# A change to a kernel

A Trainium2 kernel in Tile. Each change is traced through the code before it is run; then its result is given, and at the end why.

## The inputs

From the reference program:

~~~python
kernel_name = 'mk_seq_postln_d1_jaxref_r4_f3922a'
_drawn_inputs = setup_inputs
def setup_inputs(seed: int=0):
    np.random.seed(seed)
    _w = jnp.asarray
    def _L0_attn_setup():
        import jax, jax.numpy as jnp
        import numpy as np
        B, SEQ, EMBED, HEADS = (1, 1024, 1024, 16)
        HEAD_DIM = EMBED // HEADS
        ROT = 64
        MASKED_BIAS = -1000000000.0
        def _rotate_every_two(x):
            x1 = x[..., ::2]
            x2 = x[..., 1::2]
            return jnp.stack((-x2, x1), axis=-1).reshape(x.shape)
        def _apply_rope(x, sin, cos):
            sin = jnp.repeat(sin, 2, axis=-1)[None, :, None, :]
            cos = jnp.repeat(cos, 2, axis=-1)[None, :, None, :]
            return x * cos + _rotate_every_two(x) * sin
        key = jax.random.key(seed)
        ks = jax.random.split(key, 5)
        s = 0.02
        return {'hidden_states': jax.random.normal(ks[0], (B, SEQ, EMBED), jnp.float32), 'w_q': jax.random.normal(ks[1], (EMBED, EMBED), jnp.float32) * s, 'w_k': jax.random.normal(ks[2], (EMBED, EMBED), jnp.float32) * s, 'w_v': jax.random.normal(ks[3], (EMBED, EMBED), jnp.float32) * s, 'w_out': jax.random.normal(ks[4], (EMBED, EMBED), jnp.float32) * s}
    _L0_attn_in = _L0_attn_setup()
    def _L0_ffn_setup():
        import jax, jax.numpy as jnp
        import numpy as np
        key = jax.random.key(seed)
        k1, k2, k3 = jax.random.split(key, 3)
        B, S, D_in, D_out = (4, 512, 1024, 1024)
        x = jax.random.normal(k1, (B, S, D_in), dtype=jnp.float32)
        weight = jax.random.randint(k2, (D_out, D_in), -32, 32, dtype=jnp.int32).astype(jnp.int8)
        scales = (jax.random.uniform(k3, (D_out,), dtype=jnp.float32) * 0.002 + 0.0005).astype(jnp.float16)
        return {'x': x, 'weight': weight, 'scales': scales}
    _L0_ffn_in = _L0_ffn_setup()
    _d = {'L0_attn_hidden_states': _L0_attn_in['hidden_states'], 'L0_attn_w_q': _L0_attn_in['w_q'], 'L0_attn_w_k': _L0_attn_in['w_k'], 'L0_attn_w_v': _L0_attn_in['w_v'], 'L0_attn_w_out': _L0_attn_in['w_out'], 'L0_ffn_weight': _L0_ffn_in['weight'], 'L0_ffn_scales': _L0_ffn_in['scales']}
    _x0 = _d['L0_attn_hidden_states']
    _d['L0_attn_hidden_states'] = jax.random.normal(jax.random.fold_in(jax.random.key(seed), 1), (4, 512, 1024), dtype=_x0.dtype)
    del _x0
    return _d
def setup_inputs(seed=0):
    import zlib
    import numpy as np
    out = dict(_drawn_inputs(seed))
    spreads = {}
    factors = {}
    for name, (base, spread) in spreads.items():
        noise = np.random.default_rng([zlib.crc32(name.encode()), seed]).standard_normal(out[name].shape)
        drawn = base * np.exp(spread * noise) if base else spread * noise
        out[name] = jnp.asarray(drawn.astype(out[name].dtype))
    for name, factor in factors.items():
        out[name] = (out[name] * factor).astype(out[name].dtype)
    return out
~~~

## The kernel

This version passes the check below.

~~~python
from contextlib import ExitStack
import concourse.bass as bass
import concourse.tile as tile
from concourse import mybir
from concourse.bass import ts
from concourse.masks import make_identity
from concourse._compat import with_exitstack
FP = mybir.dt.float32
FR = mybir.dt.float32r
HP = mybir.dt.float16
I8 = mybir.dt.int8
I32 = mybir.dt.int32
AF = mybir.ActivationFunctionType
ALU = mybir.AluOpType
AX = mybir.AxisListType
P = 128
B, S, E, H, D = 4, 512, 1024, 16, 64
NC = E // P
NHP = H // 2
NI = S // P
EPS = 1e-5
SCALE = 0.125
MASKED = -1.0e9 * SCALE
KEPT = 3.4028234e38
ORDER = (1, 6, 2, 5, 3, 7, 4)
WEIGHT = {1: "A11", 2: "A12", 3: "S4", 4: "A22", 5: "S1", 6: "S2", 7: "S3"}
RIGHT = {1: "B11", 2: "B21", 3: "B22", 4: "T4", 5: "T1", 6: "T2", 7: "T3"}
@with_exitstack
def attention_ffn_kernel(
    ctx: ExitStack,
    tc: tile.TileContext,
    xT: bass.AP,
    x: bass.AP,
    wq: bass.AP,
    wk: bass.AP,
    wv: bass.AP,
    wo: bass.AP,
    w8: bass.AP,
    scales: bass.AP,
    cos: bass.AP,
    sin: bass.AP,
    out: bass.AP,
):
    nc = tc.nc
    PSUM = bass.MemoryType.PSUM
    ADD, SUB = ALU.add, ALU.subtract
    const = ctx.enter_context(tc.tile_pool(name="const", bufs=1))
    fixed = ctx.enter_context(tc.tile_pool(name="fixed", bufs=1))
    ao = [tc.dram_tile([P, NHP, S], FP, name=f"ao_{b}") for b in range(B)]
    wqk_s = [[tc.dram_tile([P, 4, 512], FP, name=f"ws_{w}_{m}") for m in range(4)] for w in range(2)]
    wo_s = [tc.dram_tile([P, 4, 512], FP, name=f"wos_{c}") for c in range(4)]
    r1 = fixed.tile([P, 60 * 256], FP, name="r1")
    va_sb = [fixed.tile([P, NHP, S], FP, name=f"va_{b}") for b in range(B)]
    def at(kb, inner):
        return r1[:, kb * 256 : kb * 256 + 4 * inner].rearrange("p (c o) -> p c o", c=4)
    def quarter(t, k, n):
        return t[:, 4 * k : 4 * k + 4, 256 * n : 256 * n + 256]
    def right_sums(R, which=(1, 2, 3, 4), engine=nc.vector):
        for n in which:
            a0, a1 = (("B12", "B11"), ("B22", "T1"), ("B22", "B12"), ("B21", "T2"))[n - 1]
            a0, a1 = R[a0], R[a1]
            if n == 3:
                R["T3"] = R["B12"]
            engine.tensor_tensor(R[f"T{n}"], a0, a1, SUB)
    pjp = ctx.enter_context(tc.tile_pool(name="pj", bufs=2, space=PSUM))
    pds = ExitStack()
    pdp = pds.enter_context(tc.tile_pool(name="pd", bufs=3, space=PSUM))
    pe = ExitStack()
    ident = const.tile([P, P], FP, name="ident")
    mask = const.tile([P, P], FP, name="mask")
    cos_sb = const.tile([P, 2, S], FP, name="cos_sb")
    sin_sb = const.tile([P, 2, S], FP, name="sin_sb")
    eps_sb = const.tile([P, 1], FP, name="eps_sb")
    warm = pjp.tile([P, 512], FP, tag="pj", name="warm")
    nc.vector.memset(sin_sb[:, 0, :], 0.0)
    for _ in range(2):
        nc.tensor.matmul(warm, lhsT=sin_sb[:, 0, :P], rhs=sin_sb[:, 0, :], start=True, stop=True)
    with tc.tile_pool(name="xv", bufs=2) as xvp, tc.tile_pool(name="tv", bufs=1) as tvp, tc.tile_pool(
        name="ws", bufs=1
    ) as wsp:
        VA = {"A11": 0, "S2": 8, "A12": 16, "S4": 24, "S1": 32, "S3": 40, "A22": 48}
        VA = {n: at(kb, 512) for n, kb in VA.items()}
        A21 = VA["S3"]
        rights = {}
        def right_v(b):
            t = xvp.tile([P, NC, S], FP, tag="xv", name=f"xv_{b}")
            R = {f"B{k + 1}{n + 1}": quarter(t, k, n) for k in range(2) for n in range(2)}
            for n in (1, 2, 4):
                R[f"T{n}"] = tvp.tile([P, 4, 256], FP, tag=f"t{n}", name=f"tv{n}_{b}")
            rights[b] = R
            return t, R
        t, R = right_v(0)
        for k, blk in ((0, "A11"), (1, "A12")):
            for c in range(4):
                nc.sync.dma_start(out=t[:, 4 * k + c, :256], in_=xT[0, :, 4 * k + c, :256])
                nc.sync.dma_start(out=VA[blk][:, c, :], in_=wv[:, 4 * k + c, :512])
        nc.sync.dma_start(out=t[:, :, 256:], in_=xT[0, :, :, 256:])
        nc.sync.dma_start(out=VA["A22"], in_=wv[:, 4:, 512:])
        nc.sync.dma_start(out=A21, in_=wv[:, :4, 512:])
        right_sums(R)
        def after_start(t):
            nc.vector.tensor_copy(t, VA["S2"][:1, 3, :1])
        for h in range(2):
            h = slice(2 * h, 2 * h + 2)
            nc.vector.tensor_tensor(VA["S1"][:, h, :], A21[:, h, :], VA["A22"][:, h, :], ADD)
            nc.vector.tensor_tensor(VA["S2"][:, h, :], VA["S1"][:, h, :], VA["A11"][:, h, :], SUB)
        for h in range(2):
            h = slice(2 * h, 2 * h + 2)
            nc.vector.tensor_tensor(VA["S3"][:, h, :], VA["A11"][:, h, :], A21[:, h, :], SUB)
            nc.vector.tensor_tensor(VA["S4"][:, h, :], VA["A12"][:, h, :], VA["S2"][:, h, :], SUB)
        make_identity(nc, ident)
        nc.gpsimd.memset(mask, KEPT)
        nc.gpsimd.affine_select(
            out=mask,
            in_=mask,
            pattern=[[-1, P]],
            compare_op=ALU.is_ge,
            fill=MASKED,
            base=0,
            channel_multiplier=1,
        )
        nc.gpsimd.memset(eps_sb, EPS)
        def values_of(b):
            R = rights.pop(b)
            va = va_sb[b]
            def at_va(h, n):
                return va[:, 4 * h : 4 * h + 4, 256 * n : 256 * n + 256].rearrange(
                    "p h (i d) -> p i h d", i=2
                )
            tiles, sums = {}, {}
            for p in (1, 2, 4, 6, 5, 3, 7) if b == 0 else ORDER:
                first = {2: 1}.get(p, p) if b else p
                if first == p:
                    tiles[p] = pdp.tile([P, 2, 512], FP, tag="d", name=f"pv_{b}_{p}")
                ps = tiles[first]
                for i in range(2):
                    for c in range(4):
                        nc.tensor.matmul(
                            ps[:, i, :],
                            lhsT=R[RIGHT[p]][:, c, ts(i, P)],
                            rhs=VA[WEIGHT[p]][:, c, :],
                            start=(first == p and c == 0),
                            stop=(c == 3),
                            skip_group_check=True,
                        )
                ps4 = ps.rearrange("p i (h d) -> p i h d", h=4)
                if p == 1:
                    sums["U"] = tvp.tile([P, 2, 512], FP, tag="u", name=f"vu_{b}")
                    nc.scalar.copy(sums["U"], ps)
                elif p == 2 and b:
                    nc.scalar.copy(at_va(0, 0), ps4)
                elif p == 2:
                    nc.vector.tensor_add(at_va(0, 0), ps4, sums["U"].rearrange("p i (h d) -> p i h d", h=4))
                elif p == 6:
                    nc.vector.tensor_add(sums["U"], ps, sums["U"])
                elif p == 5:
                    sums["V"] = tvp.tile([P, 2, 512], FP, tag="v", name=f"vv_{b}")
                    nc.vector.tensor_add(sums["V"], ps, sums["U"])
                elif p == 3:
                    nc.vector.tensor_add(at_va(0, 1), ps4, sums["V"].rearrange("p i (h d) -> p i h d", h=4))
                elif p == 7:
                    W = sums["W"] = tvp.tile([P, 2, 512], FP, tag="w", name=f"vw_{b}")
                    nc.vector.tensor_add(W, ps, sums["U"])
                    nc.vector.tensor_add(at_va(1, 1), ps4, sums["V"].rearrange("p i (h d) -> p i h d", h=4))
                    if b == 0:
                        nc.vector.tensor_add(
                            at_va(1, 0), at_va(1, 0), W.rearrange("p i (h d) -> p i h d", h=4)
                        )
                elif b == 0:
                    nc.scalar.copy(at_va(1, 0), ps4)
                else:
                    nc.vector.tensor_add(at_va(1, 0), ps4, sums["W"].rearrange("p i (h d) -> p i h d", h=4))
        def weight_sums(name, blocks, dst):
            w = wsp.tile([P, 4, 512], FP, tag="w", name=f"w_{name}")
            if name == "q0":
                for n in range(4):
                    after_start(w[:1, n, :1])
            for n, blk in enumerate(blocks):
                o = w[:, n, :]
                nc.gpsimd.dma_start(out=o.rearrange("p (c o) -> p c o", o=blk.shape[-1]), in_=blk)
            r = wsp.tile([P, 4, 512], FP, tag="s", name=f"s_{name}")
            for n, a0, a1, op in (
                (0, w[:, 2], w[:, 3], ADD),
                (1, r[:, 0], w[:, 0], SUB),
                (2, w[:, 0], w[:, 2], SUB),
                (3, w[:, 1], r[:, 1], SUB),
            ):
                nc.gpsimd.tensor_tensor(r[:, n], a0, a1, op)
            nc.gpsimd.dma_start(out=dst, in_=r)
        with tc.manual_schedule(engines={mybir.EngineType.PE}):
            for b in range(B):
                if b + 1 < B:
                    t, R = right_v(b + 1)
                    if b == 0:
                        for late in (t, cos_sb, sin_sb):
                            after_start(late[:1, 0, :1])
                    nc.sync.dma_start(out=t, in_=xT[b + 1])
                if b == 0:
                    nc.sync.dma_start(out=cos_sb, in_=cos)
                    nc.sync.dma_start(out=sin_sb, in_=sin)
                values_of(b)
                if b + 1 < B:
                    right_sums(R)
                if b < 2:
                    for m in range(2 * b, 2 * b + 2):
                        for k, w in enumerate((wq, wk)):
                            blocks = [w[2 * m + a][:, 4 * e : 4 * e + 4, :] for a in range(2) for e in range(2)]
                            weight_sums(f"{'qk'[k]}{m}", blocks, wqk_s[k][m])
                elif b == 2:
                    for c in range(4):
                        blocks = [
                            wo[:, 4 * e + c : 4 * e + c + 1, ts(a, 512)] for a in range(2) for e in range(2)
                        ]
                        weight_sums(f"o{c}", blocks, wo_s[c])
    late = ctx.enter_context(tc.tile_pool(name="late", bufs=1))
    xp = ctx.enter_context(tc.tile_pool(name="x", bufs=4))
    NG = B * NI // 2
    rows = [(b * NI + i, b * NI + i + NI // 2) for b in range(B) for i in range(NI // 2)]
    OA = {"A11": 0, "S2": 32, "A12": 40, "S1": 16, "S4": 8, "S3": 48, "A22": 24}
    OA = {n: at(kb, 512) for n, kb in OA.items()}
    x_sb, Bs = {}, {}
    lo_o, hi_o = slice(0, 512), slice(512, E)
    oprod = {}
    def load_ao(b):
        t = va_sb[2 * (b % 2)]
        for h in range(2):
            nc.sync.dma_start(out=t[:, 4 * h : 4 * h + 4, :], in_=ao[b][:, 4 * h : 4 * h + 4, :])
        R = {f"B{k + 1}{n + 1}": quarter(t, k, n) for k in range(2) for n in range(2)}
        flat = va_sb[1].rearrange("p h s -> p (h s)")
        for k, n in enumerate((1, 2, 4)):
            R[f"T{n}"] = flat[:, ts(k, 1024)].rearrange("p (c s) -> p c s", c=4)
        Bs[b] = R
    def load_x(g):
        for t in rows[g]:
            x_sb[t] = xp.tile([P, E], FP, tag="x", name=f"x_{t}")
            nc.sync.dma_start(out=x_sb[t], in_=x[ts(t, P), :])
    def load_wo():
        for p in ORDER:
            n = WEIGHT[p]
            if n[0] == "A":
                a, e = int(n[1]) - 1, int(n[2]) - 1
                nc.sync.dma_start(out=OA[n], in_=wo[:, 4 * e : 4 * e + 4, ts(a, 512)])
            else:
                for c in range(4):
                    nc.sync.dma_start(out=OA[n][:, c, :], in_=wo_s[c][:, int(n[1]) - 1, :])
    def out_product(g, p, c, pool, tag):
        b, i = divmod(g, NI // 2)
        first = {2: 1}.get(p, p)
        if first == p and c == 0:
            oprod[g, p] = pool.tile([P, 512], FP, tag=tag, name=f"y_{g}_{p}")
        ps = oprod[g, first]
        nc.tensor.matmul(
            ps,
            lhsT=Bs[b][RIGHT[p]][:, c, ts(i, P)],
            rhs=OA[WEIGHT[p]][:, c, :],
            start=(first == p and c == 0),
            stop=(c == 3),
            skip_group_check=True,
        )
        if c < 3:
            return
        xa, xb = (x_sb[t] for t in rows[g])
        if p == 1:
            oprod[g, "U"] = late.tile([P, 512], FP, tag="u", name=f"u_{g}")
            nc.scalar.copy(oprod[g, "U"], ps)
        elif p == 2:
            nc.vector.tensor_add(xa[:, lo_o], ps, xa[:, lo_o])
        elif p == 6:
            nc.vector.tensor_add(oprod[g, "U"], ps, oprod[g, "U"])
        elif p == 5:
            V = late.tile([P, 512], FP, tag="v", name=f"v_{g}")
            nc.vector.tensor_add(V, ps, oprod[g, "U"])
            nc.gpsimd.tensor_add(xb[:, lo_o], V, xb[:, lo_o])
            nc.gpsimd.tensor_add(xb[:, hi_o], V, xb[:, hi_o])
        elif p == 3:
            nc.vector.tensor_add(xb[:, lo_o], ps, xb[:, lo_o])
        elif p == 7:
            W = late.tile([P, 512], FP, tag="w", name=f"w_{g}")
            nc.vector.tensor_add(W, ps, oprod[g, "U"])
            nc.vector.tensor_add(xb[:, hi_o], ps, xb[:, hi_o])
            nc.gpsimd.tensor_add(xa[:, hi_o], W, xa[:, hi_o])
            norm(xb, f"a{rows[g][1]}")
        elif p == 4:
            nc.vector.tensor_add(xa[:, hi_o], ps, xa[:, hi_o])
            norm(xa, f"a{rows[g][0]}")
    stp = ctx.enter_context(tc.tile_pool(name="st2", bufs=4))
    def norm(r, name, stats=None):
        if stats is None:
            stats = stp.tile([P, 2, 6], FP, tag="stats", name=f"stats_{name}")
            for n in range(2):
                nc.vector.bn_stats(stats[:, n, :], r[:, ts(n, 512)])
        mv = stp.tile([P, 2], FP, tag="mv", name=f"mv_{name}")
        nc.vector.bn_aggr(mv, stats)
        rstd = stp.tile([P, 1], FP, tag="rstd", name=f"rstd_{name}")
        nc.scalar.activation(rstd, mv[:, 1:2], AF.Sqrt, bias=eps_sb)
        nc.vector.reciprocal(rstd, rstd)
        nc.vector.tensor_scalar(r, r, mv[:, 0:1], rstd, ALU.subtract, ALU.mult)
    swap = [p ^ 1 for p in range(32)]
    GROUPS = [((0, 0), (1, P)), ((2, 0),), ((3, 0),)]
    WIDE = (3 * P, 3 * P, 4 * P)
    NB = 13
    with tc.tile_pool(name="rope", bufs=2) as ropep, tc.tile_pool(name="qk", bufs=2) as qkp, tc.tile_pool(
        name="pr", bufs=1
    ) as prp, tc.tile_pool(name="prT", bufs=1) as prTp, tc.tile_pool(name="st", bufs=3) as st1, tc.tile_pool(
        name="ot", bufs=2
    ) as otp:
        units = [(b, hp) for b in range(B) for hp in range(NHP)]
        NU = len(units)
        NS = NU // 2
        qk, prod, rights, weights, held, first = {}, {}, {}, {}, [], []
        XB = {"B11": 0, "B21": 4, "B22": 12, "T1": 16, "T2": 20, "T4": 24}
        XB = {n: at(kb, 256) for n, kb in XB.items()}
        X3 = [at(8, 256), at(28, 256)]
        def load_blocks(b, *names):
            if b not in rights:
                rights[b] = dict(XB)
                rights[b]["B12"] = X3[b % 2]
            for n in names:
                k, j = int(n[1]) - 1, int(n[2]) - 1
                nc.sync.dma_start(out=rights[b][n], in_=quarter(xT[b], k, j))
        def load_su(s):
            b, m = divmod(s, NS // B)
            for j, p in enumerate(ORDER):
                n = WEIGHT[p]
                for k, w in enumerate((wq, wk)):
                    t = at(32 + 4 * j + 2 * k, P)
                    if n[0] == "A":
                        a, e = int(n[1]) - 1, int(n[2]) - 1
                        nc.sync.dma_start(out=t, in_=w[2 * m + a][:, 4 * e : 4 * e + 4, :])
                    else:
                        src = wqk_s[k][m][:, int(n[1]) - 1, :].rearrange("p (c o) -> p c o", c=4)
                        nc.sync.dma_start(out=t, in_=src)
                    weights[k, p] = t
        def rope(u, raw):
            rot = ropep.tile([P, 2, S], FP, tag="rot", name=f"rot_{u}", bufs=1)
            nc.vector.stream_shuffle(rot, raw, swap)
            nc.vector.tensor_mul(rot, rot, sin_sb)
            held.append(lambda: nc.vector.tensor_mul(raw, raw, cos_sb))
            t = qkp.tile([P, 2, S], FP, tag="qk", name=f"qk_{u}")
            held.append(lambda: nc.vector.tensor_add(t, raw, rot))
            qk[u] = t
        def release():
            while held:
                held.pop(0)()
        def qk_product(s, p, k, c):
            b = s // (NS // B)
            group = {2: 1}.get(p, p)
            if group == p and k == 0 and c == 0:
                prod[s, p] = pjp.tile([P, 2, 256], FP, tag="pj", name=f"pq_{s}_{p}")
            ps = prod[s, group]
            nc.tensor.matmul(
                ps[:, k, :],
                lhsT=weights[k, p][:, c, :],
                rhs=rights[b][RIGHT[p]][:, c, :],
                start=(group == p and k == 0 and c == 0),
                stop=(c == 3),
                skip_group_check=True,
            )
            if k == 0 or c < 3:
                return
            ua, ub = 2 * s, 2 * s + 1
            half = [slice(0, 256), slice(256, 512)]
            if p == 1:
                prod[s, "U"] = late.tile([P, 2, 256], FP, tag="u", name=f"qu_{s}")
                nc.scalar.copy(prod[s, "U"], ps)
            elif p == 2:
                prod[s, "a"] = ropep.tile([P, 2, S], FP, tag="raw", name=f"raw_{ua}")
                nc.scalar.copy(prod[s, "a"][:, :, half[0]], ps)
            elif p == 6:
                nc.vector.tensor_add(prod[s, "U"], ps, prod[s, "U"])
            elif p == 5:
                prod[s, "V"] = late.tile([P, 2, 256], FP, tag="v", name=f"qv_{s}")
                nc.vector.tensor_add(prod[s, "V"], ps, prod[s, "U"])
            elif p == 3:
                nc.vector.tensor_add(prod[s, "a"][:, :, half[1]], ps, prod[s, "V"])
                rope(ua, prod[s, "a"])
            elif p == 7:
                prod[s, "b"] = ropep.tile([P, 2, S], FP, tag="raw", name=f"raw_{ub}")
                release()
                W = prod[s, "W"] = late.tile([P, 2, 256], FP, tag="w", name=f"qw_{s}")
                nc.vector.tensor_add(W, ps, prod[s, "U"])
                nc.vector.tensor_add(prod[s, "b"][:, :, half[1]], ps, prod[s, "V"])
            elif p == 4:
                nc.vector.tensor_add(prod[s, "b"][:, :, half[0]], ps, prod[s, "W"])
                if s:
                    rope(ub, prod[s, "b"])
                else:
                    first.append(lambda: rope(ub, prod[s, "b"]))
        def tickets():
            load_blocks(0, "B12", "B11", "B21", "B22")
            right_sums(rights[0], (1, 2, 3, 4))
            refill = {
                6: lambda b: load_blocks(b, "B12", "B11"),
                5: lambda b: load_blocks(b, "B21"),
                7: lambda b: load_blocks(b, "B22"),
                4: lambda b: right_sums(rights[b], (1,)),
            }
            for s in range(NS):
                yield 0, lambda s=s: load_su(s)
                b, m = divmod(s, NS // B)
                for p in ORDER:
                    if m == NS // B - 1 and b + 1 < B and p in refill:
                        yield 0, lambda f=refill[p], b=b: f(b + 1)
                    if m == 0 and b and p in (2, 5):
                        yield 0, lambda b=b, p=p: right_sums(rights[b], (3 if p == 2 else 4,))
                    for k in range(2):
                        if m == NS // B - 1 and b + 1 < B and p == 4 and k == 1:
                            yield 0, lambda b=b: right_sums(rights[b + 1], (2,))
                        for c in range(4):
                            yield 256, lambda s=s, p=p, k=k, c=c: qk_product(s, p, k, c)
            yield 0, load_wo
            for p in ORDER:
                for c in range(4):
                    yield 512, lambda p=p, c=c: out_product(0, p, c, pjp, "pj")
        stream = tickets()
        def take(columns):
            while columns > 0:
                n, f = next(stream, (None, None))
                if n is None:
                    return
                f()
                columns -= n
        probs, prT, stats, s_ps = {}, {}, {}, {}
        def scores(u):
            nmx = st1.tile([P, 2 * NI], FP, tag="nmx", name=f"nmx_{u}")
            den = st1.tile([P, 2 * NI], FP, tag="den", name=f"den_{u}")
            rden = st1.tile([P, 2 * NI], FP, tag="rden", name=f"rden_{u}")
            stats[u] = nmx, den, rden
            t = qk.pop(u)
            for g, blocks in enumerate(GROUPS):
                ps = pdp.tile([P, 2, 512], FP, tag="d", name=f"s_{u}_{g}")
                s_ps[u, g] = ps
                for i, at in blocks:
                    n = (i + 1) * P
                    for j in range(2):
                        rows = slice(j * D, (j + 1) * D)
                        nc.tensor.matmul(
                            ps[:, j, at : at + n],
                            lhsT=t[rows, 0, ts(i, P)],
                            rhs=t[rows, 1, :n],
                            start=True,
                            stop=True,
                        )
        def maxima(u, g):
            nmx, den, rden = stats[u]
            ps = s_ps[u, g]
            for i, at in GROUPS[g]:
                diag = ps[:, :, at + i * P : at + (i + 1) * P]
                nc.vector.tensor_tensor(diag, diag, mask.unsqueeze(1).to_broadcast([P, 2, P]), ALU.min)
            for i, at in GROUPS[g]:
                n = (i + 1) * P
                nc.vector.tensor_reduce(
                    nmx[:, 2 * i : 2 * i + 2], ps[:, :, at : at + n], AX.X, ALU.max, negate=True
                )
        def softmax(u, g):
            nmx, den, rden = stats[u]
            ps = s_ps.pop((u, g))
            blocks = GROUPS[g]
            pr = prp.tile([P, 2, WIDE[g]], FP, tag=f"pr{g}", name=f"pr_{u}_{g}")
            probs[u, g] = pr
            for i, at in blocks:
                n = (i + 1) * P
                for j in range(2):
                    m = 2 * i + j
                    nc.scalar.activation(
                        pr[:, j, at : at + n],
                        ps[:, j, at : at + n],
                        AF.Exp,
                        bias=nmx[:, m : m + 1],
                        accum_out=den[:, m : m + 1],
                    )
            i0, i1 = blocks[0][0], blocks[-1][0] + 1
            nc.vector.reciprocal(rden[:, 2 * i0 : 2 * i1], den[:, 2 * i0 : 2 * i1])
            for i, at in blocks:
                n = (i + 1) * P
                for j in range(2):
                    m = 2 * i + j
                    p = pr[:, j, at : at + n]
                    nc.gpsimd.tensor_scalar(p, p, rden[:, m : m + 1], 1.0, ALU.mult, ALU.mult)
        def transposes(u, g):
            if g == 0:
                prT[u] = prTp.tile([P, 2, NB, P], FP, tag="prT", name=f"prT_{u}")
            pr = probs.pop((u, g))
            ps = pdp.tile([P, 2, 4, P], FP, tag="d", name=f"t_{u}_{g}")
            for j in range(2):
                for i, at in GROUPS[g]:
                    for kb in range(at // P, at // P + i + 1):
                        nc.tensor.transpose(ps[:, j, kb, :], pr[:, j, ts(kb, P)], ident)
            for n, (i, at) in enumerate(GROUPS[g]):
                dst = prT[u][:, :, 3 * i : 4 * i + 1, :]
                src = ps[:, :, at // P : at // P + i + 1, :]
                if (g + n) % 2 == 0:
                    nc.scalar.copy(dst, src)
                else:
                    nc.vector.tensor_copy(dst, src)
        def attend(u):
            b, hp = units[u]
            ps = pdp.tile([P, 2, 512], FP, tag="d", name=f"o_{u}")[:, 0, :]
            t = prT.pop(u)
            for kb in range(NI):
                for j in range(2):
                    nc.tensor.matmul(
                        ps[j * D : (j + 1) * D, kb * P :],
                        lhsT=va_sb[b][:, hp, kb * P + j * D : kb * P + (j + 1) * D],
                        rhs=t[:, j, 4 * kb : 3 * (NI - 1) + kb + 1 : 3, :],
                        start=(kb == 0),
                        stop=(kb == NI - 1),
                    )
            o = otp.tile([P, S], FP, tag="ot", name=f"ot_{u}")
            nc.scalar.copy(o, ps)
            nc.scalar.dma_start(out=ao[b][:, hp, :], in_=o)
        with tc.manual_schedule(engines={mybir.EngineType.PE, mybir.EngineType.DVE}):
            take(56 * 256)
            for u in range(NU):
                if u:
                    attend(u - 1)
                scores(u)
                if u == NU - 8:
                    load_ao(0)
                    load_x(0)
                    load_x(1)
                maxima(u, 0)
                maxima(u, 1)
                take(4 * 256)
                maxima(u, 2)
                softmax(u, 0)
                softmax(u, 1)
                release()
                softmax(u, 2)
                if u == 0:
                    first.pop()()
                    release()
                take(10 * 256)
                transposes(u, 0)
                take(5 * 256)
                transposes(u, 1)
                if NU - 6 <= u < NU - 2:
                    right_sums(Bs[0], (u - NU + 7,))
                take(4 * 256)
                transposes(u, 2)
                take(5 * 256)
            attend(NU - 1)
            take(56 * 256)
    pds.close()
    with tc.tile_pool(name="w8", bufs=1) as w8p, tc.tile_pool(name="row", bufs=2) as rowp, tc.tile_pool(
        name="ps_x", bufs=2, space=PSUM
    ) as ps_x, tc.tile_pool(name="ps_f", bufs=2, space=PSUM) as ps_f:
        words = va_sb[2].rearrange("p h s -> p (h s)")[:, : NC * E // 4]
        nc.sync.dma_start(out=words.bitcast(I32), in_=w8)
        w8_sb = words.bitcast(I8).rearrange("p (c o) -> p c o", c=NC)
        sc_sb = w8p.tile([P, E], HP, name="sc_sb")
        nc.sync.dma_start(out=sc_sb, in_=scales.partition_broadcast(P))
        sc32 = r1[:, 56 * 256 : 60 * 256]
        nc.gpsimd.tensor_copy(sc32, sc_sb)
        wfv = w8p.tile([P, NC, E], FR, name="wf")
        for c in range(NC):
            nc.vector.tensor_copy(wfv[:, c, :], w8_sb[:, c, :])
        r_flat = va_sb[3].rearrange("p h s -> p (h s)")
        x1T = {}
        def transpose_x1(t):
            hi = rowp.tile([P, NC, P], FR, tag="x1hi", name=f"x1hi_{t}")
            lo = rowp.tile([P, NC, P], FR, tag="x1lo", name=f"x1lo_{t}")
            x1T[t] = hi, lo
            for n in range(2):
                ps = ps_x.tile([P, 4, P], FP, tag="xT", name=f"xT_{t}_{n}")
                for c in range(4):
                    nc.tensor.transpose(ps[:, c, :], x_sb[t][:, ts(4 * n + c, P)], ident)
                cs = slice(4 * n, 4 * n + 4)
                nc.scalar.copy(hi[:, cs, :], ps)
                nc.vector.tensor_tensor(lo[:, cs, :], ps, hi[:, cs, :], ALU.subtract)
        def ffn(t, last=False):
            hi, lo = x1T.pop(t)
            r = r_flat[:, ts(t % 4, E)]
            x1 = x_sb.pop(t)
            stats = stp.tile([P, 2, 6], FP, tag="stats", name=f"stats_f{t}")
            for n in range(2):
                o = ts(n, 512)
                ps = ps_f.tile([P, 512], FP, tag="f", name=f"f_{t}_{n}")
                for c in range(NC):
                    for part in (hi, lo):
                        nc.tensor.matmul(
                            ps,
                            lhsT=part[:, c, :],
                            rhs=wfv[:, c, o],
                            start=(c == 0 and part is hi),
                            stop=(c == NC - 1 and part is lo),
                        )
                nc.vector.tensor_mul(r[:, o], ps, sc32[:, o])
                (nc.vector if last else nc.gpsimd).tensor_add(r[:, o], r[:, o], x1[:, o])
                nc.vector.bn_stats(stats[:, n, :], r[:, o])
            norm(r, f"f{t}", stats)
            (nc.sync if last else nc.gpsimd).dma_start(out=out[ts(t, P), :], in_=r)
        def part(g, ps):
            if g < NG:
                for p in ps:
                    for c in range(4):
                        out_product(g, p, c, pjp, "pj")
        with tc.manual_schedule(engines={mybir.EngineType.PE}):
            for g in range(NG):
                ta, tb = rows[g]
                if g % 2 == 0 and g // 2 + 1 < B:
                    load_ao(g // 2 + 1)
                if g:
                    ffn(rows[g - 1][0])
                    if g + 1 < NG:
                        load_x(g + 1)
                part(g + 1, (1, 6))
                transpose_x1(tb)
                part(g + 1, (2,))
                if g == NG - 1:
                    transpose_x1(ta)
                ffn(tb)
                part(g + 1, (5,))
                if g < NG - 1:
                    transpose_x1(ta)
                part(g + 1, (3, 7, 4))
                if g % 2 == 0 and g // 2 + 1 < B:
                    right_sums(Bs[g // 2 + 1])
            ffn(rows[NG - 1][0], last=True)
def kernel(
    L0_attn_hidden_states, L0_attn_w_q, L0_attn_w_k, L0_attn_w_v, L0_attn_w_out, L0_ffn_weight, L0_ffn_scales
):
    import numpy as np
    import concourse.bacc as bacc
    from concourse.bass_utils import run_bass_kernel_spmd
    def pairs(w):
        w = np.asarray(w).reshape(NHP, P, NC, P)
        return np.ascontiguousarray(w.transpose(0, 3, 2, 1))
    def rows(w):
        w = np.asarray(w).reshape(E, NC, P)
        return np.ascontiguousarray(w.transpose(2, 1, 0))
    x = np.asarray(L0_attn_hidden_states)
    inv_freq = np.float32(1.0) / np.float32(10000.0) ** (np.arange(0, D, 2, dtype=np.float32) / np.float32(D))
    angle = (np.arange(S, dtype=np.float32)[:, None] * inv_freq[None, :]).astype(np.float32)
    angle = np.tile(np.repeat(angle.T, 2, axis=0), (2, 1))
    sign = np.where(np.arange(P) % 2 == 0, -1.0, 1.0).astype(np.float32)[:, None]
    scale = np.array([SCALE, 1.0], dtype=np.float32)[None, :, None]
    arrays = {
        "xT": np.ascontiguousarray(x.reshape(B, S, NC, P).transpose(0, 3, 2, 1)),
        "x": np.ascontiguousarray(x.reshape(B * S, E)),
        "wq": pairs(L0_attn_w_q),
        "wk": pairs(L0_attn_w_k),
        "wv": rows(L0_attn_w_v),
        "wo": rows(L0_attn_w_out),
        "w8": rows(L0_ffn_weight).reshape(P, NC * E).view(np.int32),
        "scales": np.ascontiguousarray(np.asarray(L0_ffn_scales).reshape(1, E)),
        "cos": np.ascontiguousarray(np.cos(angle)[:, None, :] * scale),
        "sin": np.ascontiguousarray((np.sin(angle) * sign)[:, None, :] * scale),
    }
    nc = bacc.Bacc("TRN2", target_bir_lowering=False, num_devices=1)
    args = [
        nc.dram_tensor(f"in_{name}", a.shape, mybir.dt.from_np(a.dtype), kind="ExternalInput").ap()
        for name, a in arrays.items()
    ]
    args.append(nc.dram_tensor("out_0", (B * S, E), FP, kind="ExternalOutput").ap())
    with tile.TileContext(nc) as tc:
        attention_ffn_kernel(tc, *args)
    r = run_bass_kernel_spmd(nc, [{f"in_{k}": a for k, a in arrays.items()}], core_ids=[0])
    return np.asarray(r.results[0]["out_0"]).reshape(B, S, E)
~~~

## The check

Each version is built for the chip and then run in the instruction-level simulator with its race detector on. The run must end, and the outputs must be finite and agree with the reference within bounds. A version can fail by a data race, a semaphore race, a deadlock, NaN or inf, wrong values, a read of memory that it has not written, or a refusal by the build. The simulator fills memory that was never written with NaN and refuses most reads of bytes that still belong to an earlier tile. Tile gives a tile its slot at its first write; tiles of one tag take their slots in the order in which the code first writes them, while other ready work may be reordered; a deadlock over slots is found when the kernel is built.

## Change 1, to the kernel above

~~~diff
--- before.py
+++ after.py
@@ -73,8 +73,7 @@
     eps_sb = const.tile([P, 1], FP, name="eps_sb")
     warm = pjp.tile([P, 512], FP, tag="pj", name="warm")
     nc.vector.memset(sin_sb[:, 0, :], 0.0)
-    for _ in range(2):
-        nc.tensor.matmul(warm, lhsT=sin_sb[:, 0, :P], rhs=sin_sb[:, 0, :], start=True, stop=True)
+    nc.tensor.matmul(warm, lhsT=sin_sb[:, 0, :P], rhs=sin_sb[:, 0, :], start=True, stop=True)
     with tc.tile_pool(name="xv", bufs=2) as xvp, tc.tile_pool(name="tv", bufs=1) as tvp, tc.tile_pool(
         name="ws", bufs=1
     ) as wsp:
@@ -92,7 +91,7 @@
         t, R = right_v(0)
         for k, blk in ((0, "A11"), (1, "A12")):
             for c in range(4):
-                nc.sync.dma_start(out=t[:, 4 * k + c, :256], in_=xT[0, :, 4 * k + c, :256])
+                nc.scalar.dma_start(out=t[:, 4 * k + c, :256], in_=xT[0, :, 4 * k + c, :256])
                 nc.sync.dma_start(out=VA[blk][:, c, :], in_=wv[:, 4 * k + c, :512])
         nc.sync.dma_start(out=t[:, :, 256:], in_=xT[0, :, :, 256:])
         nc.sync.dma_start(out=VA["A22"], in_=wv[:, 4:, 512:])
@@ -150,8 +149,10 @@
                 elif p == 2 and b:
                     nc.scalar.copy(at_va(0, 0), ps4)
                 elif p == 2:
-                    nc.vector.tensor_add(at_va(0, 0), ps4, sums["U"].rearrange("p i (h d) -> p i h d", h=4))
+                    P2 = ps4
                 elif p == 6:
+                    if b == 0:
+                        nc.vector.tensor_add(at_va(0, 0), P2, sums["U"].rearrange("p i (h d) -> p i h d", h=4))
                     nc.vector.tensor_add(sums["U"], ps, sums["U"])
                 elif p == 5:
                     sums["V"] = tvp.tile([P, 2, 512], FP, tag="v", name=f"vv_{b}")
@@ -376,16 +377,18 @@
                 rope(ua, prod[s, "a"])
             elif p == 7:
                 prod[s, "b"] = ropep.tile([P, 2, S], FP, tag="raw", name=f"raw_{ub}")
-                release()
                 W = prod[s, "W"] = late.tile([P, 2, 256], FP, tag="w", name=f"qw_{s}")
                 nc.vector.tensor_add(W, ps, prod[s, "U"])
                 nc.vector.tensor_add(prod[s, "b"][:, :, half[1]], ps, prod[s, "V"])
             elif p == 4:
                 nc.vector.tensor_add(prod[s, "b"][:, :, half[0]], ps, prod[s, "W"])
-                if s:
+                b, m = divmod(s + 1, NS // B)
+                if m and s:
                     rope(ub, prod[s, "b"])
                 else:
                     first.append(lambda: rope(ub, prod[s, "b"]))
+                if m == 0 and b < B:
+                    right_sums(rights[b], (2, 3))
         def tickets():
             load_blocks(0, "B12", "B11", "B21", "B22")
             right_sums(rights[0], (1, 2, 3, 4))
@@ -401,11 +404,7 @@
                 for p in ORDER:
                     if m == NS // B - 1 and b + 1 < B and p in refill:
                         yield 0, lambda f=refill[p], b=b: f(b + 1)
-                    if m == 0 and b and p in (2, 5):
-                        yield 0, lambda b=b, p=p: right_sums(rights[b], (3 if p == 2 else 4,))
                     for k in range(2):
-                        if m == NS // B - 1 and b + 1 < B and p == 4 and k == 1:
-                            yield 0, lambda b=b: right_sums(rights[b + 1], (2,))
                         for c in range(4):
                             yield 256, lambda s=s, p=p, k=k, c=c: qk_product(s, p, k, c)
             yield 0, load_wo
@@ -510,7 +509,9 @@
             nc.scalar.copy(o, ps)
             nc.scalar.dma_start(out=ao[b][:, hp, :], in_=o)
         with tc.manual_schedule(engines={mybir.EngineType.PE, mybir.EngineType.DVE}):
-            take(56 * 256)
+            take(48 * 256)
+            release()
+            take(8 * 256)
             for u in range(NU):
                 if u:
                     attend(u - 1)
@@ -525,17 +526,18 @@
                 maxima(u, 2)
                 softmax(u, 0)
                 softmax(u, 1)
-                release()
                 softmax(u, 2)
-                if u == 0:
-                    first.pop()()
-                    release()
+                if u % NHP == NHP - 2 and u + 2 < NU:
+                    right_sums(rights[u // NHP + 1], (4,))
                 take(10 * 256)
                 transposes(u, 0)
                 take(5 * 256)
                 transposes(u, 1)
-                if NU - 6 <= u < NU - 2:
-                    right_sums(Bs[0], (u - NU + 7,))
+                while first:
+                    first.pop()()
+                release()
+                if u in (NU - 6, NU - 4):
+                    right_sums(Bs[0], (1, 2) if u == NU - 6 else (3, 4))
                 take(4 * 256)
                 transposes(u, 2)
                 take(5 * 256)
~~~

### Trace

1. Hunks in order.
 - Warm-up: one matmul into `warm` (tag "pj") instead of two.
 - Batch 0's first `t[:, 4*k+c, :256]` loads move from the sync queue to the scalar queue.
 - `values_of`: for b == 0 the `at_va(0, 0)` add moves from p == 2 into the p == 6 branch, so the product-2 "d" tile is held longer.
 - `qk_product`: `release()` leaves p == 7. At p == 4, `rope(ub)` runs directly or goes into `first`, depending on `m and s`; `right_sums(rights[b], (2, 3))` is issued at a batch change.
 - `tickets`: loses the T3/T4 and T2 tickets.
 - Prologue: `take(48*256)`, `release()`, `take(8*256)`.
 - Unit loop: `release()` and `first` move behind `transposes(u, 1)`; T4 comes at u % 8 == 6; the `Bs[0]` sums are paired at u = 26 and 28.

2. Warm-up. Does anything read `warm`? No line does. The remaining matmul has `start=True, stop=True` and reads `sin_sb[:, 0, :]`, which the memset wrote in full. The later `after_start` write and DMA into `sin_sb` are tracked write-after-read. Harmless.

3. Scalar-queue loads. The pieces are [128, 256] fp32 from DRAM to SBUF with no cast or transpose, and the Trainium skill's DMA page places plain DMAs from ACT on the hardware generator. The columns 0..255 of chunks 0..7 are still all written, and 256..511 come from the later sync DMA. `right_sums(R)` and the matmuls depend on the same tile, so the change of queue removes no wait.

4. Product 2 for b = 0. The order is 1, 2, 4, 6, 5, 3, 7, and each product has its own tile because `first` is p.
 - "d" has 3 slots: p1, p2 and p4 fill them. p6 needs one; p1's is freed by `nc.scalar.copy(sums["U"], ps)`, which depends only on p1. p4's is freed by its scalar copy.
 - Does p6 wait on P2, whose reader is traced after p6's matmuls? No: slots 1 and 4 are freed without it. p5 and p3 come after the P2 add in the code. No cycle over slots.
 - Value: in the p6 branch `P2 + U` is traced before `tensor_add(sums["U"], ps, sums["U"])`, so U is still product 1 alone. DVE is free to reorder here, but the write-after-read on U is tracked.
 - `P2` is a local of the call, set at p = 2 before p = 6, and guarded by `b == 0`. The add has one PSUM input and one SBUF input, which the PSUM page allows.

5. Ticket arithmetic. NS = 16 and NS // B = 4. Each s yields 7 × 2 × 4 = 56 columns-bearing tickets; each u takes 4+10+5+4+5 = 28. So s = 1 runs in u = 0, 1; s = 3 in u = 4, 5; s = 15 in u = 28, 29.
 - Even u: counts reach 4, 14, 19, 23, 28. p2 ends at 24, in the last take.
 - Odd u: counts reach 32, 42, 47, 51, 56. p3 ends at 40, in the `take(10 * 256)`; p7 at 48, in the `take(4 * 256)`; p4 at 56.

6. Prologue. 48 tickets end exactly after p7. p3 has run `rope(0)`, so `held` contains the cosine multiply and the add. `raw_1` is first written at p7 in a fresh slot (raw has 2), so the missing release does not block it. `release()` then writes qk[0]. The last 8 run p4: `divmod(1, 4)` = (0, 1), s = 0, hence `first`. `scores(0)` uses `qk.pop(0)`, already written.

7. Is qk[1] ready for `scores(1)`? At u = 0 `first.pop()()` runs rope(1) after `transposes(0, 1)`, then `release()` adds into it. `raw_1` got half[1] at p7 and half[0] at p4, both before. Ready.

8. Steady state, u = 3 with s = 2.
 - In `take(10 * 256)`, p3 calls `rope(4)`. Was `held` empty and rot (1 slot) free? qk[3]'s pair was released at u = 2, so yes.
 - `release()` after `transposes(3, 1)` comes at ticket 47, before p7. qk[4] is complete before `scores(4)`.
 - p4 at ticket 56: `divmod(3, 4)` = (0, 3), m and s nonzero, so `rope(5)` runs and its pair is held to u = 4's release, before `scores(5)`. rot is reused only at u = 5's p3, afterwards.
 - qk slots: qk[4] takes the slot of qk[2], whose scores are earlier on PE; qk[5] takes that of qk[3].
 - raw slots: raw_6 (s = 3, p2, u = 4) takes raw_4's, whose reader was released at u = 3. raw_7 (p7, u = 5) takes raw_5's, released at u = 4. The order of first writes stays feasible.

9. Batch change, s = 3 (u = 5). `divmod(4, 4)` = (1, 0): rope(7) goes to `first`. The rebinding of `b` follows its use in `rights[b]` in the matmul, and the lambda's `ub` and `s` are per call. `first` empties at u = 6, before `scores(7)`.

10. Blocks of batch 1. Refill loads B12, B11 before p6, B21 before p5, B22 before p7; T1 is formed before p4. Then at p4's end T2 = B22 − T1 and T3 = B22 − B12 (in place, in the other X3 buffer).
 - T1 already read B12, so overwriting it is safe. T2's region was last read by s = 3's p6.
 - T2's reader is s = 4's p6, tickets 8..15 at u = 6: later. `R["T3"]` exists before p7 at u = 7.
 - T4 at u = 6, with `rights[6 // 8 + 1]` = rights[1]: B21 − T2. Its region was last read by s = 3's p4 at u = 5; the reader is s = 4's p4 at u = 7. The DVE write comes before the PE read in trace order.
 - Middle and last: u = 14 and 22 serve batches 2 and 3; u = 30 is excluded by `u + 2 < NU`, and s = 15 gives b = 4, stopped by `b < B`.

11. Can the ordered DVE stream lock with the ordered PE stream? T2/T3 wait on the B22 load, which waits on p3, an earlier PE instruction. rope behind `transposes(u, 1)` waits on products earlier on PE; no PE instruction before that point reads its result. Each wait points backwards in the trace, so no cycle appears.

12. End. s = 15's rope(31) is popped at u = 30, before `scores(31)`. `right_sums(Bs[0], (1, 2))` at u = 26 follows `load_ao(0)` at u = 24, and (3, 4) at u = 28 precedes the first `out_product` at u = 30. va_sb[1] was last attended for u = 15. T3 overwrites B12 only after T1 has read it, and T4 reads the T2 of u = 26.

13. Weighing. Every moved producer still precedes its consumer, slots free in the order needed, and values are unchanged. The riskiest new access is the T4 write at u = 6, whose region p4 of s = 3 read; that read closes at u = 5 by the ticket count of step 5, and the next read is u = 7. The held product-2 tile is closed by `nc.scalar.copy(sums["U"], ps)` freeing a slot for p6. The forecast is a pass.

Verdict before the run: it passes the check (chance of passing: 93 in 100).

### Result

The version passed the check. It also gave the right result on a Trainium2 chip.

## Why change 1 passed

A near version deadlocked:

~~~text
DeadlockException: Deadlock detected!
Tile x_4_5318 (needed by I-5319, InstDMACopy from kernel.py::237) is waiting for a slot of tag 'x' of pool 'x' (bufs=4); all of that tag's slots are held by x_0_4023, x_1_4027, x_2_4025, x_3_4029.
Tile rot_1_849 (needed by I-850, InstStreamShuffle from kernel.py::337) is waiting for a slot of tag 'rot' of pool 'rope' (bufs=1); all of that tag's slots are held by rot_0_722.
Tile raw_2_872 (needed by I-873, InstTensorCopy from kernel.py::369) is waiting for a slot of tag 'raw' of pool 'rope' (bufs=2); all of that tag's slots are held by raw_0_699, raw_1_735.
[cut]
~~~

From that version to this one:

~~~diff
--- before.py
+++ after.py
@@ -510,5 +510,7 @@
             nc.scalar.dma_start(out=ao[b][:, hp, :], in_=o)
         with tc.manual_schedule(engines={mybir.EngineType.PE, mybir.EngineType.DVE}):
-            take(56 * 256)
+            take(48 * 256)
+            release()
+            take(8 * 256)
             for u in range(NU):
                 if u:
~~~

The easiest place to break is the single `rot` slot (`bufs=1`) at the first unit. In the prologue, product 3 runs `rope(ua, ...)` with `ua` = 0. That writes rot_0 and leaves one multiply and one add in `held`; the held `tensor_add(t, raw, rot)` is rot_0's last reader.

At u = 0 the code runs `first.pop()()` and only then `release()`. The popped `rope(1)` issues the shuffle into rot_1, so rot_0's last reader must already have been issued. The `release()` between `take(48 * 256)` and `take(8 * 256)` does this: 48 tickets end with product 7, and `first` gets `rope(1)` in the last 8. It also writes qk_0 before `scores(0)` reads it.

The near version has `take(56 * 256)` alone. The rot_1 shuffle then stands ahead of rot_0's reader in the DVE order fixed by `manual_schedule`. The message shows this: rot_1 waits (I-850) while rot_0 holds the slot. raw_2's wait on raw_0 and raw_1 is likely a consequence, as their held multiplies sit behind the stuck shuffle; x_4 likely too.

The rule, in-order DVE with one slot, comes from the code and the message. The passing kernel was protected by the `release()` in the p == 7 branch, which this change removes.

The trace in hindsight. Step 6 decided it: it counts 48 tickets to the end of product 7 and finds that `release()` there writes qk[0] before `scores(0)`. It did not connect that call with the rot slot. Step 7 follows `rope(1)` at u = 0 but checks only that its inputs are ready, and step 8 tests rot only from u = 3 on. The slot that the message names was therefore closed only by the general claim of step 11.



The result settles the doubts about the product-2 tile's slot and the moved sums for this build, and the chip run gave the right values. That `scores(0)` would read unwritten qk_0 without the release was not run; the build stopped first.

To carry over. When deferred work on an engine kept in program order is released elsewhere, check for each one-slot tag, at the first trip too, that the old tile's last reader is issued before the next tile's first write.
